# A change to a kernel

A Trainium2 kernel in Tile for eight cores. Each change is traced through the code before it is run; then its result is given, and at the end why.

## The inputs

From the reference program:

~~~python
kernel_name = 'mk_adj_preln_d1_adj_r2_c908dc'
_drawn_inputs = setup_float32
def setup_float32(seed: int=0):
    np.random.seed(seed)
    _w = jnp.asarray
    def _rec_inputs():
        import jax
        import jax.numpy as jnp
        _gk = jax.random.key(0)
        x = -8.776e-05 + 1 * jax.random.normal(jax.random.fold_in(_gk, 1), (10000, 128), jnp.float32)
        _a = jax.random.bernoulli(jax.random.fold_in(_gk, 2), 0.0002, (10000, 10000))
        _a = jnp.logical_or(_a, jnp.eye(10000, dtype=bool))
        _af = _a.astype(jnp.float32)
        _af = _af * jax.random.uniform(jax.random.fold_in(_gk, 3), (10000, 10000), jnp.float32, 0.05, 1)
        adj = _af
        return (x, adj)
    x, adj = _rec_inputs()
    def _L0_gnn_setup():
        import jax, jax.numpy as jnp
        import numpy as np
        N_USER = 10000
        N_ITEM = 10000
        HID = 128
        key = jax.random.key(0)
        k1, k2, k3, k4, k5, k6, k7 = jax.random.split(key, 7)
        scale = 1.0 / np.sqrt(HID)
        return {'user_feat': jax.random.normal(k1, (N_USER, HID), dtype=jnp.float32), 'item_feat': jax.random.normal(k2, (N_ITEM, HID), dtype=jnp.float32), 'adj': jax.random.uniform(k3, (N_USER, N_ITEM), dtype=jnp.float32), 'W_item': jax.random.uniform(k4, (HID, HID), dtype=jnp.float32, minval=-scale, maxval=scale), 'b_item': jax.random.uniform(k5, (HID,), dtype=jnp.float32, minval=-scale, maxval=scale), 'W_user': jax.random.uniform(k6, (HID, HID), dtype=jnp.float32, minval=-scale, maxval=scale), 'b_user': jax.random.uniform(k7, (HID,), dtype=jnp.float32, minval=-scale, maxval=scale)}
    _L0_gnn_all = _L0_gnn_setup()
    _L0_gnn_in = {k: v for k, v in _L0_gnn_all.items() if k in ('item_feat', 'W_item', 'b_item', 'W_user', 'b_user')}
    del _L0_gnn_all
    return {'x': x, 'adj': adj, 'L0_gnn_item_feat': _L0_gnn_in['item_feat'], 'L0_gnn_W_item': _L0_gnn_in['W_item'], 'L0_gnn_b_item': _L0_gnn_in['b_item'], 'L0_gnn_W_user': _L0_gnn_in['W_user'], 'L0_gnn_b_user': _L0_gnn_in['b_user']}
def setup_float32(seed=0):
    import zlib
    import numpy as np
    out = dict(_drawn_inputs(seed))
    spreads = {}
    factors = {}
    for name, (base, spread) in spreads.items():
        noise = np.random.default_rng([zlib.crc32(name.encode()), seed]).standard_normal(out[name].shape)
        drawn = base * np.exp(spread * noise) if base else spread * noise
        out[name] = jnp.asarray(drawn.astype(out[name].dtype))
    for name, factor in factors.items():
        out[name] = (out[name] * factor).astype(out[name].dtype)
    return out
def setup_inputs():
    return {k: jnp.asarray(v).astype(jnp.bfloat16) for k, v in setup_float32(0).items()}
~~~

## The kernel

This version passes the check below.

~~~python
from concourse import bass, mybir, masks
from concourse.libnrt import CoreAddress, get_dma_mask_from_physical
from concourse.replica_groups import logical_to_physical_core_id
BF = mybir.dt.bfloat16
F32 = mybir.dt.float32
U32 = mybir.dt.uint32
AF = mybir.ActivationFunctionType
OP = mybir.AluOpType
E = mybir.EngineType
GROUP = [list(range(8))]
P = 128
R = 1250
NT = 10
NNAT = 8
LAST_SPLIT = [(20, 30), (30, 36), (36, 40)]
def input_shard_spec():
    rows = (("core_a", "core_b", "hbm"), None)
    return {"adj": rows, "x": rows, "L0_gnn_item_feat": (("core_b", "hbm"), None)}
def peer(arm, rank):
    phys = logical_to_physical_core_id(arm.logical - arm.logical % 8 + rank, arm.node_id_4)
    to = CoreAddress.from_physical(phys)
    same = phys == arm.pa.phys
    return to, (0xFFFF if same else get_dma_mask_from_physical(arm.pa.phys, phys))
def kernel(tc, ins, outs):
    nc = tc.nc
    adj, x, out = ins["adj"], ins["x"], outs[0]
    feat = ins["L0_gnn_item_feat"]
    pid = nc.scalar.partition_id()
    with (
        tc.sbuf_pool(name="const", bufs=1) as cp,
        tc.sbuf_pool(name="tr", bufs=6) as trp,
        tc.psum_pool(name="ps", bufs=2) as psp,
        tc.psum_pool(name="pso", bufs=4) as pso,
        tc.manual_schedule(engines={E.SP, E.DVE, E.Activation, E.PE}),
    ):
        fl = cp.tile([P, 10, 2 * P], BF, name="fl")
        wi = cp.tile([P, P], BF, name="wi")
        wu = cp.tile([P, P], BF, name="wu")
        bias = cp.tile([P, 2, P], BF, name="bias")
        ident = cp.tile([P, P], BF, name="ident")
        ones = cp.tile([P, P], BF, name="ones")
        eps = cp.tile([P, 1], F32, name="eps")
        xs = cp.tile([P, NT, P], BF, name="xs")
        nat = [cp.tile([P, 4, 1280], BF, name=f"nat{i}") for i in range(NNAT)]
        nc.sync.dma_start(out=wi[:], in_=ins["L0_gnn_W_item"][:, :])
        nc.sync.dma_start(out=fl[:, 0:9, :], in_=feat[0:2304, :].rearrange("(q p e) f -> p q (e f)", p=P, e=2))
        masks.make_identity(nc, ident[:])
        nc.vector.memset(fl[96:128, 9, :], 0.0)
        nc.vector.memset(bias[:], 0.0)
        nc.vector.memset(ones[:], 0.0)
        nc.vector.memset(ones[0:1, :], 1.0)
        nc.vector.memset(eps[:], 1e-5)
        nc.vector.memset(xs[:, 8:10, :], 0.0)
        nc.sync.dma_start(out=fl[0:98, 9, :], in_=feat[2304:2500, :].rearrange("(p e) f -> p (e f)", e=2))
        nc.scalar.dma_start(out=bias[0:1, 0, :], in_=ins["L0_gnn_b_item"][:].rearrange("(o f) -> o f", o=1))
        nc.scalar.dma_start(out=bias[0:1, 1, :], in_=ins["L0_gnn_b_user"][:].rearrange("(o f) -> o f", o=1))
        nc.scalar.dma_start(out=wu[:], in_=ins["L0_gnn_W_user"][:, :])
        nc.scalar.dma_start(out=xs[:, 0:8, :].rearrange("p (s e) f -> p s (e f)", e=2),
                            in_=x[0:1024, :].rearrange("(s p e) f -> p s (e f)", p=P, e=2))
        nc.scalar.dma_start(out=xs[0:113, 8:10, :].rearrange("p e f -> p (e f)"),
                            in_=x[1024:1250, :].rearrange("(p e) f -> p (e f)", e=2))
        for i in range(1, NNAT, 2):
            nc.gpsimd.memset(nat[i][:, :, 1220:1280], 0.0)
        wT = cp.tile([P, 2, P], BF, name="wT")
        pw = psp.tile([P, 4, P], BF, name="ptr")
        nc.tensor.transpose(pw[:, 0, :], wi[:], ident[:])
        nc.scalar.copy(wT[:, 0, :], pw[:, 0, :])
        hl = cp.tile([P, 20, P], BF, name="hl")
        fT = cp.tile([P, 20, P], BF, name="fT")
        flv = fl[:].rearrange("p q (e f) -> p (q e) f", e=2)
        for g in range(5):
            pt = psp.tile([P, 4, P], BF, name="ptr")
            for k in range(4):
                nc.tensor.transpose(pt[:, k, :], flv[:, 4 * g + k, :], ident[:])
            nc.vector.tensor_copy(fT[:, 4 * g:4 * g + 4, :], pt[:])
        for g in range(5):
            ph = psp.tile([P, 4, P], F32, name="ph")
            for k in range(4):
                u = 4 * g + k
                nc.tensor.matmul(ph[:, k, :], lhsT=ones[:], rhs=bias[:, 0, :], start=True, stop=False)
                nc.tensor.matmul(ph[:, k, :], lhsT=fT[:, u, :], rhs=wT[:, 0, :], start=False, stop=True)
            nc.scalar.copy(hl[:, 4 * g:4 * g + 4, :], ph[:])
        hs = cp.tile([P, 4, 20 * P], BF, name="hs")
        every = cp.tile([P, 7, 5, 2 * P], BF, name="every")
        osb = cp.tile([P, NT, P], BF, name="osb")
        uT = cp.tile([P, NT, P], BF, name="uT")
        un = cp.tile([P, NT, P], BF, name="un")
        st = cp.tile([P, NT, 6], F32, name="st")
        mv = cp.tile([P, NT, 2], F32, name="mv")
        rstd = cp.tile([P, NT], F32, name="rstd")
        def user_branch():
            for t in range(NT):
                nc.vector.bn_stats(st[:, t, :], xs[:, t, :])
            for t in range(NT):
                nc.vector.bn_aggr(mv[:, t, :], st[:, t, :])
            nc.scalar.activation(rstd[:], mv[:, :, 1], AF.Sqrt, bias=eps[:], scale=1.0)
            nc.vector.reciprocal(rstd[:], rstd[:])
            for t in range(NT):
                nc.vector.tensor_scalar(un[:, t, :], xs[:, t, :], mv[:, t, 0:1], rstd[:, t:t + 1],
                                        OP.subtract, OP.mult)
        def user_transposes():
            pw = psp.tile([P, 4, P], BF, name="ptr")
            nc.tensor.transpose(pw[:, 0, :], wu[:], ident[:])
            nc.scalar.copy(wT[:, 1, :], pw[:, 0, :])
            for t0 in range(0, NT, 4):
                n = min(4, NT - t0)
                pt = psp.tile([P, 4, P], BF, name="ptr")
                for k in range(n):
                    nc.tensor.transpose(pt[:, k, :], un[:, t0 + k, :], ident[:])
                nc.scalar.activation(uT[:, t0:t0 + n, :], pt[:, 0:n, :], AF.Relu)
        def hblk(q, e):
            o = (2 * (q // 4) + e) * P
            return hs[:, q % 4, o:o + P]
        pos = {}
        def load(t, hf):
            s, eo = t // 2, t % 2
            rows = adj[256 * s:256 * s + 256, :] if s < 4 else adj[1024:1250, :]
            rows = rows.rearrange("(m e) j -> e m j", e=2)[eo]
            n = nat[(2 * t + hf) % NNAT]
            tr = trp.tile([P, 20, 4, 64], BF, name="tr")
            parts = LAST_SPLIT if (t == NT - 1 and hf == 1) else [(20 * hf, 20 * hf + 20)]
            for qa, qb in parts:
                la = 64 * (qa - 20 * hf)
                w = min(64 * qb, 2500) - 64 * qa
                for a in range(4):
                    c0 = 2500 * a + 64 * qa
                    nb = 4 if s < 4 else 3
                    nc.sync.dma_start(
                        out=n[32 * a:32 * a + 32, 0:nb, la:la + w],
                        in_=rows[0:32 * nb, c0:c0 + w].rearrange("(b r) j -> r b j", r=32))
                    if s == 4:
                        nc.sync.dma_start(out=n[32 * a:32 * a + 17, 3, la:la + w], in_=rows[96:113, c0:c0 + w])
                ql = qa - 20 * hf
                nq = qb - qa
                nc.vector.transpose(
                    tr[:, ql:ql + nq].bitcast(U32).rearrange("p q b r -> p b q r"),
                    n[:, :, la:la + 64 * nq].bitcast(U32).rearrange("p b (q r) -> p b q r", r=32))
            return tr
        def mms(t, hf, tr):
            if hf == 0:
                pos[t] = pso.tile([P, P], F32, name="po")
            po = pos[t]
            for ql in range(20):
                q = hf * 20 + ql
                trv = tr[:, ql, :, :].rearrange("p b (r e) -> p (b r) e", e=2)
                for e in range(2):
                    nc.tensor.matmul(po[:], lhsT=trv[:, :, e], rhs=hblk(q, e), start=(q == 0 and e == 0), stop=False)
            if hf == 1:
                nc.tensor.matmul(po[:], lhsT=uT[:, t, :], rhs=wT[:, 1, :], start=False, stop=False)
                nc.tensor.matmul(po[:], lhsT=ones[:], rhs=bias[:, 1, :], start=False, stop=True)
        with tc.collective(replica_groups=GROUP, shared_outs=[hs[:], every[:]], sems=6) as cc:
            for arm in tc.SwitchCoreId([mybir.EngineType.Pool], n=128):
                me = arm.logical % 8
                k = me % 4
                xf = []
                for i in range(4):
                    dsts = []
                    for r in range(me - k, me - k + 4):
                        to, m = peer(arm, r)
                        assert m == 0xFFFF
                        dsts.append(bass.Dst(hs[32 * k:32 * k + 32, i, :], rid=to.rid, pnc=to.pnc,
                                             write_sem=cc.sems[0].sem))
                    src = hl[32 * i:32 * i + 32, :, :].rearrange("p u f -> p (u f)")
                    xf.append(bass.RemoteDMATransfer(dma_engine_mask=0xF << (4 * i), srcs=[src], dsts=dsts))
                cc.remote_dma_fused(xf)
            cc.wait_inc(cc.sems[0], 64, acquire=[hs[:]])
            def epi(t):
                nc.vector.scalar_tensor_tensor(osb[:, t, :], pos.pop(t)[:], 0.0, xs[:, t, :], OP.max, OP.add)
                if t % 2 == 0:
                    return
                s = t // 2
                sem = cc.sems[1 + s]
                for arm in tc.SwitchCoreId([mybir.EngineType.Pool], n=128):
                    me = arm.logical % 8
                    if me == 0:
                        total = sum(bin(peer(arm, r)[1]).count("1") for r in range(1, 8))
                        cc.wait_inc(sem, total, acquire=[every[:, :, s, :]])
                    else:
                        to, m = peer(arm, 0)
                        cc.remote_dma(every[:, me - 1, s, :], osb[:, t - 1:t + 1, :].rearrange("p e f -> p (e f)"),
                                      remote_sem=sem, pid=to.pnc, routing_id=to.rid, dma_engine_mask=m)
                n = P if s < 4 else 113
                nr = 2 * n
                r0 = 256 * s
                nc.scalar.dma_start(
                    out=out[r0:r0 + nr, :].rearrange("(p e) f -> p (e f)", e=2),
                    in_=osb[0:n, t - 1:t + 1, :].rearrange("p e f -> p (e f)"), cond=pid < 1)
                dst = out[R:, :].rearrange("(k i) f -> i k f", k=7)[r0:r0 + nr]
                nc.scalar.dma_start(
                    out=dst.rearrange("(p e) k f -> p k (e f)", e=2),
                    in_=every[0:n, :, s, :], cond=pid < 1)
            due = {}
            for t in range(NT - 1):
                due.setdefault(2 * t + 2 + max(0, 3 - t), []).append(t)
            trs = [load(0, 0), load(0, 1)]
            user_branch()
            user_transposes()
            mms(0, 0, trs[0])
            mms(0, 1, trs[1])
            for i in range(2, 2 * NT):
                tr = load(i // 2, i % 2)
                mms(i // 2, i % 2, tr)
                for t in due.get(i, []):
                    epi(t)
            epi(NT - 1)
~~~

## The check

Each version is built for the chip and then run in the instruction-level simulator with its race detector on. The run must end, and the outputs must be finite and agree with the reference within bounds. A version can fail by a data race, a semaphore race, a deadlock, NaN or inf, wrong values, a read of memory that it has not written, or a refusal by the build. The simulator fills memory that was never written with NaN and refuses most reads of bytes that still belong to an earlier tile. Tile gives a tile its slot at its first write; tiles of one tag take their slots in the order in which the code first writes them, while other ready work may be reordered; a deadlock over slots is found when the kernel is built.

## Change 1, to the kernel above

~~~diff
--- before.py
+++ after.py
@@ -11,7 +11,7 @@
 P = 128
 R = 1250
 NT = 10
-NNAT = 8
+NNAT = 6
 LAST_SPLIT = [(20, 30), (30, 36), (36, 40)]
 def input_shard_spec():
     rows = (("core_a", "core_b", "hbm"), None)
@@ -25,7 +25,6 @@
     nc = tc.nc
     adj, x, out = ins["adj"], ins["x"], outs[0]
     feat = ins["L0_gnn_item_feat"]
-    pid = nc.scalar.partition_id()
     with (
         tc.sbuf_pool(name="const", bufs=1) as cp,
         tc.sbuf_pool(name="tr", bufs=6) as trp,
@@ -36,14 +35,17 @@
         fl = cp.tile([P, 10, 2 * P], BF, name="fl")
         wi = cp.tile([P, P], BF, name="wi")
         wu = cp.tile([P, P], BF, name="wu")
-        bias = cp.tile([P, 2, P], BF, name="bias")
+        bias = cp.tile([P, P], BF, name="bias")
+        bi = cp.tile([P, P], BF, name="bi")
         ident = cp.tile([P, P], BF, name="ident")
         ones = cp.tile([P, P], BF, name="ones")
         eps = cp.tile([P, 1], F32, name="eps")
         xs = cp.tile([P, NT, P], BF, name="xs")
+        natl = [cp.tile([P, 4, 64 * (b - a)], BF, name=f"natl{a}") for a, b in LAST_SPLIT]
         nat = [cp.tile([P, 4, 1280], BF, name=f"nat{i}") for i in range(NNAT)]
-        nc.sync.dma_start(out=wi[:], in_=ins["L0_gnn_W_item"][:, :])
-        nc.sync.dma_start(out=fl[:, 0:9, :], in_=feat[0:2304, :].rearrange("(q p e) f -> p q (e f)", p=P, e=2))
+        nc.scalar.dma_start(out=wi[:], in_=ins["L0_gnn_W_item"][:, :])
+        nc.sync.dma_start(out=fl[:, 0:5, :], in_=feat[0:1280, :].rearrange("(q p e) f -> p q (e f)", p=P, e=2))
+        nc.sync.dma_start(out=fl[:, 5:9, :], in_=feat[1280:2304, :].rearrange("(q p e) f -> p q (e f)", p=P, e=2))
         masks.make_identity(nc, ident[:])
         nc.vector.memset(fl[96:128, 9, :], 0.0)
         nc.vector.memset(bias[:], 0.0)
@@ -52,13 +54,14 @@
         nc.vector.memset(eps[:], 1e-5)
         nc.vector.memset(xs[:, 8:10, :], 0.0)
         nc.sync.dma_start(out=fl[0:98, 9, :], in_=feat[2304:2500, :].rearrange("(p e) f -> p (e f)", e=2))
-        nc.scalar.dma_start(out=bias[0:1, 0, :], in_=ins["L0_gnn_b_item"][:].rearrange("(o f) -> o f", o=1))
-        nc.scalar.dma_start(out=bias[0:1, 1, :], in_=ins["L0_gnn_b_user"][:].rearrange("(o f) -> o f", o=1))
+        nc.scalar.dma_start(out=bi[:], in_=ins["L0_gnn_b_item"][:].rearrange("(o f) -> o f", o=1).broadcast_to([P, P]))
+        nc.scalar.dma_start(out=bias[0:1, :], in_=ins["L0_gnn_b_user"][:].rearrange("(o f) -> o f", o=1))
         nc.scalar.dma_start(out=wu[:], in_=ins["L0_gnn_W_user"][:, :])
         nc.scalar.dma_start(out=xs[:, 0:8, :].rearrange("p (s e) f -> p s (e f)", e=2),
                             in_=x[0:1024, :].rearrange("(s p e) f -> p s (e f)", p=P, e=2))
         nc.scalar.dma_start(out=xs[0:113, 8:10, :].rearrange("p e f -> p (e f)"),
                             in_=x[1024:1250, :].rearrange("(p e) f -> p (e f)", e=2))
+        nc.vector.memset(natl[-1][:, :, 2500 - 64 * LAST_SPLIT[-1][0]:], 0.0)
         for i in range(1, NNAT, 2):
             nc.gpsimd.memset(nat[i][:, :, 1220:1280], 0.0)
         wT = cp.tile([P, 2, P], BF, name="wT")
@@ -68,19 +71,25 @@
         hl = cp.tile([P, 20, P], BF, name="hl")
         fT = cp.tile([P, 20, P], BF, name="fT")
         flv = fl[:].rearrange("p q (e f) -> p (q e) f", e=2)
+        hcopies = []
+        pts = {}
+        def f_transposes(g):
+            pts[g] = psp.tile([P, 4, P], BF, name="ptr")
+            for k in range(4):
+                nc.tensor.transpose(pts[g][:, k, :], flv[:, 4 * g + k, :], ident[:])
+            nc.scalar.copy(fT[:, 4 * g:4 * g + 4, :], pts[g][:])
+        f_transposes(0)
         for g in range(5):
-            pt = psp.tile([P, 4, P], BF, name="ptr")
-            for k in range(4):
-                nc.tensor.transpose(pt[:, k, :], flv[:, 4 * g + k, :], ident[:])
-            nc.vector.tensor_copy(fT[:, 4 * g:4 * g + 4, :], pt[:])
-        for g in range(5):
+            if g < 4:
+                f_transposes(g + 1)
             ph = psp.tile([P, 4, P], F32, name="ph")
             for k in range(4):
                 u = 4 * g + k
-                nc.tensor.matmul(ph[:, k, :], lhsT=ones[:], rhs=bias[:, 0, :], start=True, stop=False)
-                nc.tensor.matmul(ph[:, k, :], lhsT=fT[:, u, :], rhs=wT[:, 0, :], start=False, stop=True)
-            nc.scalar.copy(hl[:, 4 * g:4 * g + 4, :], ph[:])
-        hs = cp.tile([P, 4, 20 * P], BF, name="hs")
+                nc.tensor.matmul(ph[:, k, :], lhsT=fT[:, u, :], rhs=wT[:, 0, :], start=True, stop=True)
+            hcopies.append(nc.vector.tensor_tensor(hl[:, 4 * g:4 * g + 4, :], ph[:],
+                                                   bi[:].rearrange("p (o f) -> p o f", o=1).broadcast_to([P, 4, P]),
+                                                   OP.add))
+        hs = [cp.tile([P, 4, 10 * P], BF, name=f"hs{i}") for i in range(2)]
         every = cp.tile([P, 7, 5, 2 * P], BF, name="every")
         osb = cp.tile([P, NT, P], BF, name="osb")
         uT = cp.tile([P, NT, P], BF, name="uT")
@@ -109,32 +118,37 @@
                     nc.tensor.transpose(pt[:, k, :], un[:, t0 + k, :], ident[:])
                 nc.scalar.activation(uT[:, t0:t0 + n, :], pt[:, 0:n, :], AF.Relu)
         def hblk(q, e):
-            o = (2 * (q // 4) + e) * P
-            return hs[:, q % 4, o:o + P]
+            o = (2 * (q % 20 // 4) + e) * P
+            return hs[q // 20][:, q % 4, o:o + P]
         pos = {}
+        gates = {(0, 1, 0): [2], (0, 1, 2): [4]}
         def load(t, hf):
             s, eo = t // 2, t % 2
             rows = adj[256 * s:256 * s + 256, :] if s < 4 else adj[1024:1250, :]
             rows = rows.rearrange("(m e) j -> e m j", e=2)[eo]
             n = nat[(2 * t + hf) % NNAT]
             tr = trp.tile([P, 20, 4, 64], BF, name="tr")
-            parts = LAST_SPLIT if (t == NT - 1 and hf == 1) else [(20 * hf, 20 * hf + 20)]
-            for qa, qb in parts:
-                la = 64 * (qa - 20 * hf)
+            parts = [(20 * hf, 20 * hf + 20, n)]
+            if t == NT - 1 and hf == 1:
+                parts = [(qa, qb, natl[i]) for i, (qa, qb) in enumerate(LAST_SPLIT)]
+            for qa, qb, n in parts:
                 w = min(64 * qb, 2500) - 64 * qa
                 for a in range(4):
                     c0 = 2500 * a + 64 * qa
                     nb = 4 if s < 4 else 3
-                    nc.sync.dma_start(
-                        out=n[32 * a:32 * a + 32, 0:nb, la:la + w],
+                    d = nc.sync.dma_start(
+                        out=n[32 * a:32 * a + 32, 0:nb, 0:w],
                         in_=rows[0:32 * nb, c0:c0 + w].rearrange("(b r) j -> r b j", r=32))
+                    for h in gates.get((t, hf, a), []):
+                        tc.add_manual_dep(d.ins, hcopies[h].ins.name,
+                                          mybir.DependencyInfo(mybir.DependencyClass.Sync, mybir.DependencyReason.DATA))
                     if s == 4:
-                        nc.sync.dma_start(out=n[32 * a:32 * a + 17, 3, la:la + w], in_=rows[96:113, c0:c0 + w])
+                        nc.sync.dma_start(out=n[32 * a:32 * a + 17, 3, 0:w], in_=rows[96:113, c0:c0 + w])
                 ql = qa - 20 * hf
                 nq = qb - qa
                 nc.vector.transpose(
                     tr[:, ql:ql + nq].bitcast(U32).rearrange("p q b r -> p b q r"),
-                    n[:, :, la:la + 64 * nq].bitcast(U32).rearrange("p b (q r) -> p b q r", r=32))
+                    n[:, :, 0:64 * nq].bitcast(U32).rearrange("p b (q r) -> p b q r", r=32))
             return tr
         def mms(t, hf, tr):
             if hf == 0:
@@ -147,48 +161,49 @@
                     nc.tensor.matmul(po[:], lhsT=trv[:, :, e], rhs=hblk(q, e), start=(q == 0 and e == 0), stop=False)
             if hf == 1:
                 nc.tensor.matmul(po[:], lhsT=uT[:, t, :], rhs=wT[:, 1, :], start=False, stop=False)
-                nc.tensor.matmul(po[:], lhsT=ones[:], rhs=bias[:, 1, :], start=False, stop=True)
-        with tc.collective(replica_groups=GROUP, shared_outs=[hs[:], every[:]], sems=6) as cc:
-            for arm in tc.SwitchCoreId([mybir.EngineType.Pool], n=128):
-                me = arm.logical % 8
-                k = me % 4
-                xf = []
-                for i in range(4):
-                    dsts = []
-                    for r in range(me - k, me - k + 4):
-                        to, m = peer(arm, r)
-                        assert m == 0xFFFF
-                        dsts.append(bass.Dst(hs[32 * k:32 * k + 32, i, :], rid=to.rid, pnc=to.pnc,
-                                             write_sem=cc.sems[0].sem))
-                    src = hl[32 * i:32 * i + 32, :, :].rearrange("p u f -> p (u f)")
-                    xf.append(bass.RemoteDMATransfer(dma_engine_mask=0xF << (4 * i), srcs=[src], dsts=dsts))
-                cc.remote_dma_fused(xf)
-            cc.wait_inc(cc.sems[0], 64, acquire=[hs[:]])
+                nc.tensor.matmul(po[:], lhsT=ones[:], rhs=bias[:], start=False, stop=True)
+        with tc.collective(replica_groups=GROUP, shared_outs=[hs[0][:], hs[1][:], every[:]], sems=7) as cc:
+            for hf in range(2):
+                for arm in tc.SwitchCoreId([E.Pool], n=128):
+                    me = arm.logical % 8
+                    k = me % 4
+                    xf = []
+                    for i in range(4):
+                        dsts = []
+                        for r in range(me - k, me - k + 4):
+                            to, m = peer(arm, r)
+                            assert m == 0xFFFF
+                            dsts.append(bass.Dst(hs[hf][32 * k:32 * k + 32, i, :], rid=to.rid, pnc=to.pnc,
+                                                 write_sem=cc.sems[hf].sem))
+                        src = hl[32 * i:32 * i + 32, 10 * hf:10 * hf + 10, :].rearrange("p u f -> p (u f)")
+                        xf.append(bass.RemoteDMATransfer(dma_engine_mask=0xF << (4 * i), srcs=[src], dsts=dsts))
+                    cc.remote_dma_fused(xf)
+            for hf in range(2):
+                cc.wait_inc(cc.sems[hf], 64, acquire=[hs[hf][:]])
             def epi(t):
                 nc.vector.scalar_tensor_tensor(osb[:, t, :], pos.pop(t)[:], 0.0, xs[:, t, :], OP.max, OP.add)
                 if t % 2 == 0:
                     return
                 s = t // 2
-                sem = cc.sems[1 + s]
+                sem = cc.sems[2 + s]
                 for arm in tc.SwitchCoreId([mybir.EngineType.Pool], n=128):
                     me = arm.logical % 8
                     if me == 0:
                         total = sum(bin(peer(arm, r)[1]).count("1") for r in range(1, 8))
+                        n = P if s < 4 else 113
+                        r0 = 256 * s
+                        nc.gpsimd.dma_start(
+                            out=out[r0:r0 + 2 * n, :].rearrange("(p e) f -> p (e f)", e=2),
+                            in_=osb[0:n, t - 1:t + 1, :].rearrange("p e f -> p (e f)"))
                         cc.wait_inc(sem, total, acquire=[every[:, :, s, :]])
+                        dst = out[R:, :].rearrange("(k i) f -> i k f", k=7)[r0:r0 + 2 * n]
+                        nc.gpsimd.dma_start(
+                            out=dst.rearrange("(p e) k f -> p k (e f)", e=2),
+                            in_=every[0:n, :, s, :])
                     else:
                         to, m = peer(arm, 0)
                         cc.remote_dma(every[:, me - 1, s, :], osb[:, t - 1:t + 1, :].rearrange("p e f -> p (e f)"),
                                       remote_sem=sem, pid=to.pnc, routing_id=to.rid, dma_engine_mask=m)
-                n = P if s < 4 else 113
-                nr = 2 * n
-                r0 = 256 * s
-                nc.scalar.dma_start(
-                    out=out[r0:r0 + nr, :].rearrange("(p e) f -> p (e f)", e=2),
-                    in_=osb[0:n, t - 1:t + 1, :].rearrange("p e f -> p (e f)"), cond=pid < 1)
-                dst = out[R:, :].rearrange("(k i) f -> i k f", k=7)[r0:r0 + nr]
-                nc.scalar.dma_start(
-                    out=dst.rearrange("(p e) k f -> p k (e f)", e=2),
-                    in_=every[0:n, :, s, :], cond=pid < 1)
             due = {}
             for t in range(NT - 1):
                 due.setdefault(2 * t + 2 + max(0, 3 - t), []).append(t)
~~~

### Trace

1. The diff, hunk by hunk.
 - NNAT goes from 8 to 6, so the `nat` ring has 6 slots. `pid` goes.
 - `bias` shrinks to [P, P]. `bi` is new, and so are three `natl` tiles of 640, 384 and 256 columns.
 - `wi` loads on the scalar queue; the `fl` load is split at q=5.
 - `bi` is a broadcast load. One `natl[-1]` tail memset is added.
 - Feature transposes are pipelined one group ahead on tag `ptr`, with the copies on ScalarE. The item bias moves from a matmul into a DVE add. `hcopies` keeps the five adds.
 - `hs` becomes two tiles and `hblk` is re-indexed.
 - `load` gains gates, and the last half tile uses `natl`.
 - The exchange becomes two fused sends on sems 0 and 1. The output sems become 2..6, sems=7.
 - Output stores move to the gpsimd queue inside the arm `me == 0`.

2. Feature path. `fl[:, 0:5]` takes 1280 rows (5×256) and `fl[:, 5:9]` takes 1024, ending at 2304. Row group 9 keeps its memset of partitions 96..127 and the load of 0..97. Group g=0 reads flv 0..3, g=2 reads 8..11 and g=4 reads 16..19, all of them written.

3. Can the `ptr` tag (2 slots) lock up? First writes go pw, pts0, pts1, and so on. pts1 needs pw's slot, released by `nc.scalar.copy(wT...)`, which depends only on `wi` and `ident`. pts2 needs pts0, released by the fT copy of group 0, which waits on nothing later. PE writes pts1, then the matmuls of group 0. For `ph`, group 2 needs the DVE add of group 0, whose inputs are ph0 and `bi`. No cycle forms. PSUM holds 2+2+4 = 8 banks.

4. Does `start=True` four times in one `ph` bank lose data? The Trainium skill's PSUM page states that such a matmul clears the written bits of its bank, not the data. Each column block now gets one complete matmul, so nothing accumulates afterwards. The DVE add reads one PSUM input and one SBUF input, which is legal. `bi` is [P, P] viewed as [P, 4, P] with a zero step, and its DMA writes all 128 partitions.

5. Is the bias still added properly elsewhere? `bias[0:1, :]` holds b_user, the other rows are zero, and `ones` has only row 0 set. `rhs=bias[:]` gives b_user on every row.

6. hs indexing. q=0, e=0 gives o=0 in hs[0]; q=19, e=1 gives 2·4+1=9, so the last block of hs[0]; q=20 gives block 0 of hs[1]; q=39 gives block 9. The senders put u=0..9 in hs[0] and u=10..19 in hs[1]. Old u was 2·(q//4)+e; q=20 gave 10, now hs[1] block 0. They agree.

7. Semaphores. Each receiver gets from four senders four transfers on 4 engines each: 4·4·4 = 64 per half, and the halves use separate sems. Output sem 2+s runs 2..6 under sems=7. Each wait acquires the tile it covers, and the stores in arm 0 follow the wait that acquires `every`.

8. Gates. The DMA of (0,1,a=0) waits on hcopies[2], and that of a=2 on hcopies[4]. These adds depend on `fl`, queued earlier on sync, and come before the tile transposes on DVE. No loop of waits.

9. `nat` ring at 6. Index (2t+hf)%6 keeps parity: even slots take 1280 columns, odd ones 1220 plus the gpsimd memset of 1220..1279. First trips t=0..2 fill slots 0..5 with s<4, nb=4, so every partition and block is written. At t=8, slots 4 and 5 are reused with s=4; rows 17..31 of block 3 hold old finite adjacency values. At t=9, hf=0, slot 0 is likewise already full.

10. `natl` at t=9, hf=1: who writes all its bytes? Parts are (20,30), (30,36), (36,40), with w 640, 384 and 196. The tail 196..255 of natl[2] comes from `natl[-1][:, :, 2500 - 64 * LAST_SPLIT[-1][0]:]`, start 2500-2304=196. Here s=4, so nb=3: the first DMA writes `n[32a:32a+32, 0:3, 0:w]` and the second `n[32a:32a+17, 3, 0:w]`.

11. That leaves block 3, partitions 32a+17..32a+31, columns 0..w, in all three tiles. Each `natl` tile is used only here; no earlier load wrote it, unlike slot `nat[19 % 8]` before the change. No memset covers it save the 196..255 tail of the last. The passing code relied on older tiles having filled that slot; the new tiles have no such history.

12. Is it read? `nc.vector.transpose` takes `n[:, :, 0:64 * nq]`, all 128 partitions and all four blocks. The unwritten words land in `tr[:, q, 3, 2·17..63]`. In `mms`, `(b r)` gives lhsT columns 96+17..127 = 113..127, and `lhsT=trv[:, :, e]` takes all 128 columns. So the matmuls multiply the NaN fill into po rows 113..127 of t=9.

13. Does it stay hidden? The final stores take `[0:113]`, so an output array may not show it. But po rows 113..127 become NaN, `scalar_tensor_tensor` reads all of po into osb, and osb is sent to `every` with all 128 partitions. The check counts a read of unwritten memory and NaN on the way, so unreached output rows do not excuse it.

14. Remaining: space. `nat` drops by 20480 bytes per partition, `natl` adds 4·1280·2 = 10240, and `hs` is equal in total; the sum shrinks. Store shapes equal the old ones.

15. Forecast: the unwritten rows of `natl` are met on every schedule at the last half tile. The u32 transpose moves the fill as bits; the bf16 matmuls are where it shows as NaN. A refusal as a never-written read is the close second reading; all other places close.

Verdict before the run: it produces NaN or inf (chance of passing: 8 in 100).

### Result

The version read memory that it had not written, or went out of bounds.

~~~text
concourse.bass_interp.WorkerFailure: Worker process crashed during simulation: 1 (exit code 1), 2 (exit code 1), 3 (exit code 1), 4 (exit code 1), 5 (exit code 1), 6 (exit code 1), 7 (exit code 1), 8 (exit code 1)
Worker 1 raised RuntimeError: Attempt to read data for sbuf tensor natl20_117 (id: 15) accessed memory that's partially uninitialized
(The other workers' errors are in this exception's `raised`, and on stderr.)
~~~

## Trying a fix

Step 11 already found this fault. Worker 1's `natl20_117` is `natl[0]`, named after part (20, 30). The message calls it partially uninitialized: block 3 at partitions 32a+17 to 32a+31. All three `natl` tiles need that block filled before their loads.

~~~diff
--- before.py
+++ after.py
@@ -62,4 +62,6 @@
         nc.scalar.dma_start(out=xs[0:113, 8:10, :].rearrange("p e f -> p (e f)"),
                             in_=x[1024:1250, :].rearrange("(p e) f -> p (e f)", e=2))
+        for nl in natl:
+            nc.vector.memset(nl[:, 3, :], 0.0)
         nc.vector.memset(natl[-1][:, :, 2500 - 64 * LAST_SPLIT[-1][0]:], 0.0)
         for i in range(1, NNAT, 2):
~~~

The three memsets write block 3 on all 128 partitions; the loads then overwrite the first 17 rows of each 32 and fill blocks 0 to 2. The old tail memset covers columns 196 to 255. No space or semaphore count changes, and the memsets wait for nothing. The remaining risk is a second fault in the split exchange or the Pool stores, which the early stop could have hidden. Chance of passing: 88 in 100.

The patched version passed the check.

The run confirms that the three block 3 memsets cure the fault and that no second one was hidden; the patched version was not run on a chip. The patch gives up none of the change. It writes more than needed: only partitions 32a+17 to 32a+31 lacked a writer, and in the last tile columns 196 to 255 of block 3 are zeroed twice. No other printed place needs mending.

## Why change 1 failed

The check's rule decides it: every byte that `nc.vector.transpose` reads must have been written. Before the change the half tile went into `nat[19 % 8]`, slot 3, which earlier loads with nb=4 had filled.

On a chip (not run) the leftover bytes would reach only lhsT columns 113 to 127, hence only those rows of `po`, and both stores take `0:n` with n=113. Only the checker objects.

The trace in hindsight. The cause was right, but the forecast named NaN, while the run stopped earlier, at the read itself. Steps 10 and 11 decided it, and they hold.

Step 15 is false: "the bf16 matmuls are where it shows as NaN"; the run stopped before them, at the transpose's read. Steps 12 and 13 carry the same claim on to `po`, `osb` and `every`, which this half tile never reached in the run. Step 7 is false in "the stores in arm 0 follow the wait": the `osb` store stands before `cc.wait_inc`, only the `every` store after it, and that wait executes nothing but holds later accesses of `every`.

The patched version, which shares all other lines, passed, so in the check no fault lay in the slots, gates, semaphores or `hs`.

To carry over. When a partly filled load moves from a reused ring slot to a new tile of its own, list which partitions, blocks and columns its DMAs and memsets write, and compare that with the full range its reader takes.
